# A change to a kernel

A Trainium2 kernel in raw Bass. Each change is traced through the code before it is run; then its result is given, and at the end why.

## The inputs

From the reference program:

~~~python
kernel_name = 'mk_adj_preln_d4_adj_256_5be0ea'
~~~

The reference program's inputs, by name, type and shape:

~~~text
x: float32 [4096, 256]
adj: int32 [4096, 4096]
L0_gnn_W: float32 [256, 256]
L0_gnn_a: float32 [4, 128]
L1_gnn_W: float32 [256, 256]
L1_gnn_a: float32 [512, 1]
L2_gnn_weights: float32 [4, 256, 64]
L2_gnn_biases: float32 [4, 64]
L2_gnn_phis: float32 [4, 128, 1]
L3_gnn_Wq: float32 [256, 256]
L3_gnn_bq: float32 [256]
L3_gnn_Wk: float32 [256, 256]
L3_gnn_bk: float32 [256]
L3_gnn_Wv: float32 [256, 256]
L3_gnn_bv: float32 [256]
~~~

## The kernel

This version passes the check below. Parts that the changes do not touch are left out, as marked.

~~~python
import concourse.bass as bass
from concourse import mybir
from contextlib import ExitStack
F32 = mybir.dt.float32
BF16 = mybir.dt.bfloat16
FP8 = mybir.dt.float8e4
I32 = mybir.dt.int32
I16 = mybir.dt.int16
ALU = mybir.AluOpType
ACT = mybir.ActivationFunctionType
AX = mybir.AxisListType.X
P = 128
N = 4096
D = 256
T = N // P
SLOTS = 24
KT = 10
# ... lines 18 to 37 left out
LAYERS = [Layer(0, 4, 0.2, 1e30), Layer(1, 1, 0.01, 9e15), Layer(2, 4, 0.2, 1e9), Layer(3, 4, None, None)]
# ... lines 39 to 49 left out
def weight_loads(L, io, wx, bx, ab):
# ... lines 51 to 63 left out
    for s in range(2):
        if L.n == 0:
            v = io["a0"][:, 64 * s:64 * s + 64]
        elif L.n == 1:
# ... lines 68 to 73 left out
class Dense:
    def __init__(self, nc, ctx, own, io):
# ... lines 76 to 80 left out
        sb = lambda n, s, d=F32: own.enter_context(nc.sbuf_tensor("d_" + n, s, d))
# ... lines 82 to 143 left out
    def scalar(self, e):
# ... lines 145 to 150 left out
        for L in LAYERS:
# ... lines 152 to 209 left out
    def vector(self, e):
        st, x, h, pr, y = self.st, self.x, self.h, self.pr, self.y
        c16, a16, mk, wx, bx, ab = self.c16, self.a16, self.mk, self.wx, self.bx, self.ab
        ps = self.ps
        ld, v0, a0, p0 = 0, 0, 0, 0
        for L in LAYERS:
# ... lines 216 to 332 left out
    def tensor(self, e):
        ps, c16, a16 = self.ps, self.c16, self.a16
# ... lines 335 to 337 left out
        for L in LAYERS:
# ... lines 339 to 401 left out
class Sparse:
    def __init__(self, nc, ctx, io, ps):
        self.io, self.ps = io, ps
# ... lines 405 to 416 left out
        self.iotas, self.begun, self.signed, self.spanned = sem("iotas"), sem("begun"), sem("signed"), sem("spanned")
        self.split, self.rowed, self.taken, self.listed = sem("split"), sem("rowed"), sem("taken"), sem("listed")
# ... lines 419 to 422 left out
        self.q_proj, self.q0_ok, self.r_ok, self.q1_ok = sem("q_proj"), sem("q0"), sem("r"), sem("q1")
# ... lines 424 to 435 left out
        self.tab_d = [dr(f"tab{L.n}", [N, L.row]) for L in LAYERS]
# ... lines 437 to 461 left out
        with ExitStack() as tables:
# ... lines 463 to 468 left out
            with ExitStack() as own:
                s2 = lambda n, s, d=F32: sb(n, s, d, own)
# ... lines 471 to 483 left out
            with ExitStack() as own:
                s2 = lambda n, s, d=F32: sb(n, s, d, own)
                s2("under", [P, 6 * KT * LAYERS[0].row])
# ... lines 487 to 496 left out
        with ExitStack() as own:
            s2 = lambda n, s, d=F32: sb(n, s, d, own)
            self.gb = s2("gb", [P, LOW + RING * KT * LAYERS[0].row])
# ... lines 500 to 506 left out
            self.own, self.hit, self.missed = s2("own", [P, 2, 20]), s2("hit", [P, 20]), s2("missed", [P, 20])
    def bank(self, b, a=0, n=512):
        return self.ps[:, 512 * b + a:512 * b + a + n]
    def rows(self, L, t, n=1):
# ... lines 511 to 515 left out
    def tiles(self, n):
        return (2 * n, 2 * n + 1) if n < 15 else (n + 15,)
# ... lines 518 to 541 left out
    def s_part(self, U):
        L, z, u = LAYERS[U // (3 * T)], U // 3 % 2, U % 3
# ... lines 544 to 559 left out
    def sp_look(self, e):
# ... lines 561 to 563 left out
        self.sp_weights(e, LAYERS[0])
# ... lines 565 to 611 left out
    def sp_layer(self, e, L, lo, hi):
        if lo == 0:
            self.sp_d0(e, L, 0)
            if L.n < 3:
                e.wait_ge(self.projected, T * (L.n + 1))
                self.sp_weights(e, LAYERS[L.n + 1])
# ... lines 618 to 628 left out
        for n in range(lo, hi):
# ... lines 630 to 638 left out
        if hi == 17:
# ... lines 640 to 671 left out
    def gp_edges(self, e):
# ... lines 673 to 680 left out
        e.iota(self.own[:, 0, :].rearrange("p (t k) -> p t k", t=2), [[P, 2], [0, KT]], base=0, channel_multiplier=0,
               allow_small_or_imprecise_dtypes=True).then_inc(self.iotas)
    def gp_gather(self, e, L, t):
        gb, s = self.rows(L, t), t % L.ring
        if L.n == 0:
            e.wait_ge(self.listed, t // 4 + 1)
# ... lines 687 to 693 left out
    def gp_layer(self, e, L, lo, hi):
        if lo == 0:
# ... lines 696 to 699 left out
            if L.n == 3:
                e.wait_ge(self.q_proj, T)
            for t in range(L.ring):
                self.gp_gather(e, L, t)
        for t in range(2 * lo + L.ring, min(2 * hi + L.ring, T)):
            self.gp_gather(e, L, t)
    def act_look(self, e):
# ... lines 707 to 713 left out
        for q in range(32):
# ... lines 715 to 719 left out
            if r == 0:
# ... lines 721 to 724 left out
                if m:
                    self.act_turned(e, 0, m - 1)
            elif r == 2:
                self.act_turned(e, 0, m - 1)
            else:
                if m:
                    self.act_rows(e, 0, m - 1)
# ... lines 732 to 739 left out
        self.act_turned(e, 0, 15)
        self.act_rows(e, 0, 15)
# ... lines 742 to 757 left out
    def act_edges(self, e):
        e.wait_ge(self.iotas, 1)
        e.wait_ge(self.begun, 1)
        for t in range(T):
            if t > 1:
                e.wait_ge(self.spanned, t - 1)
            e.activation(self.sgn[:, t % 2, :], self.iotaE, ACT.Sign,
                         bias=self.small[:, 7, t:t + 1]).then_inc(self.signed)
    def act_root(self, e, l, m):
        st, t = self.stat, self.tiles(m)
        a, b = t[0] % 2, t[-1] % 2 + 1
        e.wait_ge(self.var_ok, self.norms(l, m) + 1)
        e.activation(st[:, 18 + a:18 + b], st[:, 16 + a:16 + b], ACT.Sqrt).then_inc(self.rooted)
    def act_hidden(self, e, l, m):
        st = self.stat
        e.wait_ge(self.normed, self.norms(l, m) + 1)
        if l == 1:
            if m >= 2:
                old = self.group(self.tiles(m)[0] - 4)
                e.wait_ge(self.tab_out[old % 2], self.stored(1, old))
                e.wait_ge(self.si_ok, self.units(1, m - 1))
        else:
            e.wait_ge(self.turned, self.units(l, m))
        for t in self.tiles(m):
            j = t % 2
            h = self.tbt[:, t % 4, 0:D] if l == 1 else self.hb[:, j, :]
            e.activation(h, self.xs[:, t, :], ACT.Relu, bias=st[:, 22 + j:23 + j],
                         scale=st[:, 20 + j:21 + j]).then_inc(self.hidden)
    def act_turned(self, e, l, m):
        t = (2 * m, 2 * m + 1) if l == 0 else self.tiles(m)
        a, b = t[0] % 2, t[-1] % 2 + 1
        e.wait_ge(self.turned, self.units(l, m) + 1)
        e.wait_ge(self.projected, T * l + t[0])
        if l == 3:
            e.wait_ge(self.q_proj, t[0])
        e.activation(self.hT[:, a:b].rearrange("p j k m -> p (j k m)"), self.bank(6, D * a, D * (b - a)),
                     ACT.Copy).then_inc(self.hT_ok)
    def act_rows(self, e, l, m):
        L = LAYERS[l]
        H = L.heads
        cols = D + 2 * H
        tiles = (2 * m, 2 * m + 1) if l == 0 else self.tiles(m)
        if l == 3:
            for t in tiles:
                kv = self.tb[:, 512 * (t % 2):512 * (t % 2) + 512]
                e.wait_ge(self.projected, T * 3 + t + 1)
                if t >= 2:
                    e.wait_ge(self.tab_out[t % 2], self.stored(3, t - 2))
                else:
                    e.wait_ge(self.tab_out[0], self.stored(2, 16))
                    e.wait_ge(self.tab_out[1], self.stored(2, 15))
                e.activation(kv, self.bank(7), ACT.Copy).then_inc(self.tabbed)
                e.wait_ge(self.tabbed, T * 3 + t + 1)
                e.dma_start(self.tab_d[3][P * t:P * t + P, :], kv, allow_slow_non_contiguous=True
                            ).then_inc(self.tab_out[t % 2], 16)
            return
        if m >= 2:
            if l != 1:
                old = m - 2 if l == 0 else self.group(tiles[0] - 4)
                e.wait_ge(self.tab_out[old % 2], self.stored(l, old))
            e.wait_ge(self.si_ok, self.units(l, m - 1))
        for t in tiles:
            e.wait_ge(self.projected, T * l + t + 1)
            if l == 1:
                e.activation(self.hw(m)[:, t % 2, :], self.bank(7, 0, D), ACT.Copy)
                e.activation(self.tbt[:, t % 4, D:cols], self.bank(7, D, 2 * H), ACT.Copy).then_inc(self.tabbed)
            else:
                e.activation(self.tbt[:, t % 4, 0:cols], self.bank(7, 0, cols), ACT.Copy).then_inc(self.tabbed)
        e.wait_ge(self.tabbed, T * l + tiles[-1] + 1)
        a = tiles[0] % 4
        e.dma_start(self.tab_d[l].rearrange("(t p) d -> p t d", p=P)[:, tiles[0]:tiles[-1] + 1, 0:D + H],
                    self.tbt[:, a:a + len(tiles), 0:D + H],
                    allow_slow_non_contiguous=True).then_inc(self.tab_out[m % 2], 16)
    def act_q0(self, e, m):
        t = self.tiles(m)
        a, b = t[0] % 2, t[-1] % 2 + 1
        e.wait_ge(self.q_proj, t[-1] + 1)
        e.wait_ge(self.q_st, 16 * m)
        e.activation(self.qs[:, a:b, 0:D], self.bank(0, D * a, D * (b - a)).rearrange("p (j d) -> p j d", d=D), ACT.Copy,
                     scale=0.125).then_inc(self.q0_ok)
    def hw(self, m):
        return self.tmp[:, 1 + m % 2, :].rearrange("p (j d) -> p j d", j=2)
    def act_q1(self, e, m):
        t = self.tiles(m)
        a, b = t[0] % 2, t[-1] % 2 + 1
        e.wait_ge(self.r_ok, m + 1)
        e.activation(self.qs[:, a:b, D:2 * D], self.qr[:, a:b], ACT.Copy).then_inc(self.q1_ok)
    def act_onehot(self, e, L, t):
# ... lines 846 to 851 stand in the diff
            many, k0 = self.many(U)
            for i in range(many):
                m = e.activation(self.s_part(U)[:, i, :], self.count[:], ACT.Square,
                                 bias=self.irel[:, t, k0 + i:k0 + i + 1], scale=-1.0)
            m.then_inc(self.apart)
        for U in range(3 * g, 3 * g + 3):
            e.wait_ge(self.apart, (U if L.n == 0 else U - 6 * T) + 1)
            e.activation(self.s_part(U), self.s_part(U), ACT.Relu, bias=self.ones[:, 0:1], scale=-4.0).then_inc(self.S_ok)
    def act_exp_elu(self, e, t):
        e.wait_ge(self.ex_in, t + 1)
        e.activation(self.em, self.em, ACT.Exp).then_inc(self.ex_out)
    def act_double(self, e, n):
        w = 4 * len(self.tiles(n))
        raw = self.sc[:, 0:KT * w].rearrange("p (k n) -> p k n", k=KT)
        twice = self.sc2[:, 0:2 * HC * w].rearrange("p (k s n) -> p k s n", k=HC, s=2)
        e.wait_ge(self.dotted, 5 * (self.tiles(n)[-1] + 1))
        e.wait_ge(self.turned_raw, 51 + n)
        for s in range(2):
            m = e.activation(twice[:, :, s, :], raw[:, 4 * s:4 * s + HC, :], ACT.Copy)
        m.then_inc(self.raw_ok)
    def act_exp(self, e, L, n):
        H, G, tiles = L.heads, 17 * L.n + n, self.tiles(n)
        c = len(tiles)
        pt = self.bank(2, 0, HC * 2 * c * H).rearrange("p (k s t h) -> p k s t h", k=HC, s=2, t=c)
        e.wait_ge(self.back, G + 1)
        if L.n == 1:
            to = self.pw[:, n % 2, 0:KT * c].rearrange("p (k t h) -> p k t h", k=KT, t=c)
            if n >= 2:
                e.wait_ge(self.S_ok, 3 * (T + self.tiles(n - 1)[0]))
            for s in range(2):
                e.activation(to[:, 5 * s:5 * s + 5], pt[:, s:s + 5, s], ACT.Exp).then_inc(self.p_ok)
            return
        to = self.p_bank(L, n)
        if n:
            e.wait_ge(self.weighed, 96 * max(L.n - 1, 0) + 3 * tiles[0])
        e.activation(to[:, 0:5], pt[:, 0:5, 0], ACT.Exp)
        e.activation(to[:, 5:10], pt[:, 1:6, 1], ACT.Exp).then_inc(self.p_ok)
        if L.n == 3:
            for t in range(c):
                to = self.tile_p(L, tiles[t])
                e.activation(to[:, 0:5], pt[:, 0:5, 0, t], ACT.Exp)
                m = e.activation(to[:, 5:10], pt[:, 1:6, 1, t], ACT.Exp)
        else:
            to = self.pair_p(L, n)
            e.activation(to[:, 0:5], pt[:, 0:5, 0], ACT.Exp)
            m = e.activation(to[:, 5:10], pt[:, 1:6, 1], ACT.Exp)
        m.then_inc(self.p_ok)
# ... lines 899 to 990 stand in the diff
        if L.n == 3:
            b = bx[0:1, 0:3 * D]
            e.tensor_copy(self.bs[0:1, :], b).then_inc(self.v)
            e.wait_ge(self.v, vs.up())
            e.tensor_tensor(b, b, self.bs[0:1, :], ALU.subtract).then_inc(self.v)
            e.wait_ge(self.v, vs.up())
            e.tensor_copy(self.bias_part(1), b).then_inc(self.bs_ok)
            e.wait_ge(self.bs_ok, 1)
            e.tensor_tensor(b, b, self.bias_part(1), ALU.subtract).then_inc(self.v)
            e.wait_ge(self.v, vs.up())
            e.tensor_copy(self.bias_part(2), b).then_inc(self.bs_ok)
            return
        ab = tmp[:, 0, :].rearrange("p (s n) -> p s n", s=2)
        prod = tmp[:, 1, :].rearrange("p (k n) -> p k n", k=2)
        for s in (1, 0):
            dst = D + (H if s == 0 else 0)
            e.tensor_tensor(prod, wx[:, :, 0:D], wide(ab[:, s, :], 1, 2), ALU.mult).then_inc(self.v)
            e.wait_ge(self.v, vs.up())
            e.tensor_reduce(wx[:, :, dst:dst + H], prod.rearrange("p k (h d) -> p k h d", h=H), AX,
                            ALU.add).then_inc(self.v)
            e.wait_ge(self.v, vs.up())
            if L.n == 2:
                e.tensor_tensor(prod[0:1, 0, :], bx[0:1, 0:D], ab[0:1, s, :], ALU.mult).then_inc(self.v)
                e.wait_ge(self.v, vs.up())
                e.tensor_reduce(bx[0:1, dst:dst + H], prod[0:1, 0, :].rearrange("p (h d) -> p h d", h=H), AX,
                                ALU.add).then_inc(self.v)
                e.wait_ge(self.v, vs.up())
        e.nop().then_inc(self.w_ok)
    def bias_part(self, n):
        return self.tmp[0:1, n, 0:384].bitcast(BF16)
    def vec_stats(self, e, t):
# ... lines 1022 to 1024 left out
    def vec_var(self, e, l, m):
        st, vs, t = self.stat, self.vs, self.tiles(m)
        mv = st[:, 12:16].rearrange("p (j s) -> p j s", j=2)
        a, b = t[0] % 2, t[-1] % 2 + 1
        e.wait_ge(self.v, vs.n)
        for j in range(a, b):
            e.bn_aggr(mv[:, j, :], st[:, 6 * j:6 * j + 6]).then_inc(self.v)
            vs.up()
        e.wait_ge(self.v, vs.n)
        e.tensor_scalar(st[:, 16 + a:16 + b], mv[:, a:b, 1], EPS, None, ALU.add).then_inc(self.var_ok)
    def vec_norm(self, e, l, m):
        st, vs, t = self.stat, self.vs, self.tiles(m)
        mv = st[:, 12:16].rearrange("p (j s) -> p j s", j=2)
        a, b = t[0] % 2, t[-1] % 2 + 1
        e.wait_ge(self.rooted, self.norms(l, m) + 1)
        e.wait_ge(self.hidden, T * l + t[0])
        e.reciprocal(st[:, 20 + a:20 + b], st[:, 18 + a:18 + b]).then_inc(self.v)
        e.wait_ge(self.v, vs.up())
        e.scalar_tensor_tensor(st[:, 22 + a:22 + b], mv[:, a:b, 0], -1.0, st[:, 20 + a:20 + b], ALU.mult,
                               ALU.mult).then_inc(self.normed)
    def vec_si(self, e, l, m):
        L, vs = LAYERS[l], self.vs
        tiles = (2 * m, 2 * m + 1) if l == 0 else self.tiles(m)
        H, a, c, t0 = L.heads, tiles[0] % 4, len(tiles), tiles[0]
        src = self.tbt[:, a:a + c, D + H:D + 2 * H]
        si = [self.si3[:, t0:t0 + c, n, 0:H] for n in range(3)]
        r = self.sr[:, 0:c * H].rearrange("p (j h) -> p j h", j=c)
        e.wait_ge(self.tabbed, T * l + tiles[-1] + 1)
        e.tensor_copy(si[0], src).then_inc(self.v)
        e.wait_ge(self.v, vs.up())
        e.tensor_tensor(r, src, si[0], ALU.subtract).then_inc(self.v)
        e.wait_ge(self.v, vs.up())
        e.tensor_copy(si[1], r).then_inc(self.v)
        e.wait_ge(self.v, vs.up())
        if l == 1:
            x = self.xs[:, t0:t0 + c, :]
            e.tensor_tensor(x, x, self.hw(m)[:, t0 % 2:t0 % 2 + c], ALU.add)
        e.tensor_tensor(si[2], r, si[1], ALU.subtract).then_inc(self.si_ok)
    def vec_r(self, e, m):
        t = self.tiles(m)
        a, b = t[0] % 2, t[-1] % 2 + 1
        e.wait_ge(self.q0_ok, m + 1)
        e.scalar_tensor_tensor(self.qr[:, a:b], self.bank(0, D * a, D * (b - a)).rearrange("p (j d) -> p j d", d=D), 0.125,
                               self.qs[:, a:b, 0:D], ALU.mult, ALU.subtract).then_inc(self.r_ok)
    def vec_q2(self, e, m):
        t = self.tiles(m)
        a, b = t[0] % 2, t[-1] % 2 + 1
        e.wait_ge(self.q1_ok, m + 1)
        e.tensor_tensor(self.qs[:, a:b, 2 * D:3 * D], self.qr[:, a:b], self.qs[:, a:b, D:2 * D],
                        ALU.subtract).then_inc(self.q2_ok)
    def vec_look(self, e):
# ... lines 1076 to 1079 left out
        self.vec_weights(e, LAYERS[0])
        for s in range(9):
            if s < 8:
                self.vec_norm4(e, s)
            if s:
                self.vec_words(e, s - 1)
                self.vec_si(e, 0, 2 * s - 2)
                self.vec_decode(e, s - 1)
                if s < 8:
                    self.vec_si(e, 0, 2 * s - 1)
# ... lines 1090 to 1092 left out
        self.vec_si(e, 0, 15)
# ... lines 1094 to 1210 left out
    def vec_span(self, e, t):
        sm = self.small
        e.wait_ge(self.signed, t + 1)
        e.scalar_tensor_tensor(self.ST[:, t, :], self.iotaE, sm[:, 6, t:t + 1], self.sgn[:, t % 2, :], ALU.is_lt,
                               ALU.is_equal, saturate=False).then_inc(self.spanned)
    def vec_edges(self, e):
# ... lines 1217 to 1232 left out
        for g in range(8):
# ... lines 1234 to 1250 left out
            e.tensor_scalar(self.idx[:, 4 * g:4 * g + 4, :].rearrange("p t k -> p (t k)"), self.jv[:], -1.0, 0.0,
                            ALU.add, ALU.max).then_inc(self.listed)
# ... lines 1253 to 1264 left out
    def vec_scores(self, e, L, n):
        vs, H, G, tiles = self.vs, L.heads, 17 * L.n + n, self.tiles(n)
# ... lines 1267 to 1288 left out
    def vec_dots(self, e, t):
        L, n = LAYERS[3], self.group(t)
# ... lines 1291 to 1309 left out
    def vec_shift(self, e, L, n):
        vs, G = self.vs, 17 * L.n + n
        rows = 2 * len(self.tiles(n)) * L.heads
        pc = self.ps[0:rows, 1024:1024 + HE]
        F, d0 = self.F[0:rows, :], self.d0[0:rows, G % 2, :]
        e.wait_ge(self.turned_raw, G + 1)
        e.wait_ge(self.d0_in[G % 2], 16 * (G // 2 + 1))
        if G:
            e.wait_ge(self.back, G)
        e.tensor_tensor_scan(F, d0[:, 0:HE], pc, SEG, ALU.add, ALU.max).then_inc(self.v)
        e.wait_ge(self.v, vs.up())
        e.tensor_tensor_scan(F[:, ::-1], d0[:, HE:0:-1], F[:, ::-1], SEG, ALU.add, ALU.max).then_inc(self.v)
        e.wait_ge(self.v, vs.up())
        e.tensor_tensor(F, pc, F, ALU.subtract).then_inc(self.shifted)
    def vec_mutual(self, e, n):
        vs, L, tiles = self.vs, LAYERS[0], self.tiles(n)
        t0, c = tiles[0], len(tiles)
        g16 = self.rows(L, t0, c).rearrange("p t k w -> p (t k) w").bitcast(I16)
        theirs = g16[:, :, 2 * (D + 4):2 * (D + 4) + SLOTS]
        met = self.met[:, 0:KT * c * SLOTS].rearrange("p (c s) -> p c s", s=SLOTS)
        irel = self.irel[:, t0:t0 + c, :].rearrange("p t k -> p (t k)")
        own, hit = self.own[:, 1, 0:KT * c], self.hit[:, 0:KT * c]
        e.wait_ge(self.iotas, 5)
        e.scalar_tensor_tensor(own, irel, float(P * t0), self.own[:, 0, 0:KT * c], ALU.add, ALU.add).then_inc(self.v)
        e.wait_ge(self.v, vs.up())
        e.wait_ge(self.lists_out, 16)
        e.tensor_tensor(met, theirs, wide(own, 2, SLOTS), ALU.is_equal).then_inc(self.v)
        e.wait_ge(self.v, vs.up())
        e.tensor_reduce(hit, met, AX, ALU.add).then_inc(self.v)
        e.wait_ge(self.v, vs.up())
        e.scalar_tensor_tensor(hit, hit, -1.0, irel, ALU.add, ALU.mult).then_inc(self.v)
        e.wait_ge(self.v, vs.up())
        e.reduce_sum(self.missed[:, n:n + 1], hit, AX).then_inc(self.v)
        vs.up()
# ... lines 1344 to 1351 left out
        t, S, (many, k0) = U // 3 % T, self.s_part(U), self.many(U)
# ... lines 1353 to 1377 left out
    def vec_finish(self, e, L, t):
# ... lines 1379 to 1393 left out
            e.tensor_scalar(em, y[:], 0.0, None, ALU.min).then_inc(self.ex_in)
            e.scalar_tensor_tensor(x, y[:], 0.0, x, ALU.max, ALU.add).then_inc(self.v)
            e.wait_ge(self.v, vs.up())
            e.wait_ge(self.ex_out, t + 1)
            e.scalar_tensor_tensor(x, em, -1.0, x, ALU.add, ALU.add).then_inc(self.x_new)
        else:
            e.tensor_tensor(x, x, y[:], ALU.add).then_inc(self.x_new)
        e.wait_ge(self.x_new, T * max(L.n - 1, 0) + t + 1)
    def vec_spread(self, e, L, n):
        for t in self.tiles(n):
            if L.n == 1:
                for U in range(3 * (T + t), 3 * (T + t) + 3):
                    self.vec_onehot(e, L, U)
            else:
                self.vec_weigh(e, L, t)
    def vec_done(self, e, L, t):
        self.vec_finish(e, L, t)
        self.vec_stats(e, t)
    def vec_layer(self, e, L, lo, hi):
        l = L.n + 1
        if lo == 0:
            if L.n == 1:
                self.vec_symmetric(e)
                e.tensor_copy(self.ramp(), self.count[:]).then_inc(self.ruler)
            if L.n < 3:
                self.vec_weights(e, LAYERS[l])
                self.vec_scores(e, L, 0)
            else:
                self.vec_dots(e, 0)
                self.vec_dots(e, 1)
            self.vec_shift(e, L, 0)
            if L.n == 0:
# ... lines 1426 to 1503 stand in the diff
            s, r, m = q // 4, q % 4, q // 2
            e.wait_ge(self.conv, q + 1)
            if r == 0:
                e.wait_ge(self.keyed, 2 * s)
                for j in range(4):
                    e.matmul(self.bank(j, 0, 9 * T), self.onesb[0:1, :], self.wrow[:], start=True, stop=False)
            for b in range(8):
                for j in range(4):
                    a = 9 * (8 * r + b)
                    x = e.matmul(self.bank(j, a, 9), self.a8[:, q % 2, b, P * j:P * j + P], self.bits[:], start=False,
                                 stop=(8 * r + b == T - 1))
            x.then_inc(self.piled)
            if r % 2:
                self.pe_hidden(e, 0, m)
            elif m:
                self.pe_project(e, 0, m - 1)
            if q == 19:
                w = self.wx[:, :, GW:GW + 2 * D]
                e.wait_ge(self.squared, 1)
                for c in range(2):
                    x = e.matmul(self.bank(5)[0:1, :], self.ones[:, 0:1], w[:, c, :], start=(c == 0), stop=(c == 1))
                x.then_inc(self.normsq)
        self.pe_project(e, 0, 15)
        e.wait_ge(self.ruled, 1)
        e.wait_ge(self.worded, 8)
        e.matmul(self.bank(0, 0, T), self.tmp[:, 0, 0:P], self.deg[:], start=True, stop=True)
        e.matmul(self.bank(0, T, T), self.ones[:], self.deg[:], start=True, stop=True).then_inc(self.offset)
        e.wait_ge(self.voted, 1)
        e.matmul(self.bank(0, 64, 1)[0:1, :], self.stat[:, 63:64], self.ones[:, 0:1], start=True,
                 stop=True).then_inc(self.votes)
    def pe_edges(self, e):
        e.wait_ge(self.split, 1)
        e.wait_ge(self.tabbed, T)
        for g in range(8):
# ... lines 1538 to 1540 left out
            for j in range(4):
                t = 4 * g + j
                e.wait_ge(self.spanned, t + 1)
# ... lines 1544 to 1548 left out
        e.wait_ge(self.listed, 8)
        for k in range(KT):
            m = e.transpose(self.ps[0:T, P * k:P * k + P], self.irel[:, :, k], self.ident[:])
        m.then_inc(self.rel_t)
        e.wait_ge(self.irt_ok, 1)
    def pe_hidden(self, e, l, m):
        tiles = (2 * m, 2 * m + 1) if l == 0 else self.tiles(m)
        e.wait_ge(self.hidden, T * l + tiles[-1] + 1)
        e.wait_ge(self.hT_ok, self.units(l, m))
        for t in tiles:
            h = self.tbt[:, t % 4, 0:D] if l == 1 else self.hb[:, t % 2, :]
            for k in range(2):
                x = e.transpose(self.bank(6, D * (t % 2) + P * k, P), h[:, P * k:P * k + P], self.ident[:])
        x.then_inc(self.turned)
    def pe_project(self, e, l, m):
        cols = D + 2 * LAYERS[l].heads
        e.wait_ge(self.hT_ok, self.units(l, m) + 1)
        if m == 0:
            if l == 3:
                e.wait_ge(self.bs_in, 32)
            else:
                e.wait_ge(self.w_ok, l + 1)
        for t in (2 * m, 2 * m + 1) if l == 0 else self.tiles(m):
            j = t % 2
            e.wait_ge(self.tabbed, T * l + t)
            a, b = (D, 3 * D) if l == 3 else (0, cols)
            o = self.bank(7, 0, b - a)
            for k in range(2):
                x = e.matmul(o, self.hT[:, j, k, :], self.wx[:, k, a:b], start=(k == 0), stop=(k == 1 and l < 2))
            if l == 2:
                x = e.matmul(o, self.ones[0:1, :], self.bx[0:1, a:b], start=False, stop=True)
            if l == 3:
# ... lines 1581 to 1587 stand in the diff
            for k in range(2):
                e.matmul(o, self.hT[:, j, k, :], self.wx[:, k, 0:D], start=(k == 0), stop=False)
            e.matmul(o, self.onesb[:], self.bs[:, 0:D], start=False, stop=True).then_inc(self.q_proj)
    def pe_expand(self, e, L, n):
        H, tiles = L.heads, self.tiles(n)
        c = len(tiles)
        sx = self.bank(3, 0, 3 * KT * c * H)
        e.wait_ge(self.si_ok, min(n, 15) + 1 if L.n == 0 else self.units(L.n, n) + 1)
        for t in range(c):
            for k in range(KT):
                o = 3 * (k * c * H + t * H)
                m = e.matmul(sx[:, o:o + 3 * H].rearrange("p (s h) -> p s h", s=3),
                             self.ST[:, tiles[t], P * k:P * k + P], self.si3[:, tiles[t], :, 0:H], start=True, stop=True)
        m.then_inc(self.expanded)
    def pe_expand_q(self, e, x):
        t, c = x // 5, x % 5
        if c == 0:
            e.wait_ge(self.q_in[t % 2], 16 * (t // 2 + 1))
        if x >= 3:
            e.wait_ge(self.q_mul, x - 2)
        for i in range(2):
            for s in range(3):
                k = 2 * c + i
                m = e.matmul(self.bank((0, 6, 7)[x % 3], D * i, D), self.ST[:, t, P * k:P * k + P],
                             self.qs[:, t % 2, D * s:D * s + D], start=(s == 0), stop=(s == 2))
        m.then_inc(self.q_exp)
    def pe_turn(self, e, L, n):
        G, rows = 17 * L.n + n, 2 * len(self.tiles(n)) * L.heads
        pc = self.ps[0:rows, 1024:1024 + HE]
        twice = self.sc2[:, 0:HC * rows].rearrange("p (k n) -> p k n", k=HC)
        e.wait_ge(self.raw_ok, G + 1)
        e.wait_ge(self.p_ok, 2 * G)
        for k in range(HC):
            m = e.transpose(pc[:, P * k:P * k + P], twice[:, k, :], self.ident[:])
        m.then_inc(self.turned_raw)
    def pe_turn_back(self, e, L, n):
        G, rows = 17 * L.n + n, 2 * len(self.tiles(n)) * L.heads
        pt, F = self.bank(2, 0, HC * rows), self.F[0:rows, :]
        e.wait_ge(self.shifted, G + 1)
        for k in range(HC):
            m = e.transpose(pt[:, rows * k:rows * (k + 1)], F[:, P * k:P * k + P], self.ident[0:rows, 0:rows])
        m.then_inc(self.back)
    def pe_add(self, e, L, U):
        t, u, S = U // 3 % T, U % 3, self.s_part(U)
        g, (many, k0) = U // 3, self.many(U)
        o, _, _ = self.out_bank(L, t)
        lo = D - 4 if L.n == 3 else 0
        g4 = self.rows(L, t)
        if L.n == 1:
            e.wait_ge(self.ones_ok, self.group(t) + 1)
        else:
            e.wait_ge(self.weighed, 96 * max(L.n - 1, 0) + 3 * t + u + 1)
            e.wait_ge(self.p_ok, 2 * (17 * L.n + self.group(t) + 1))
        e.wait_ge(self.S_ok, U + 1)
        if u == 0 and g >= 2:
            e.wait_ge(self.evac, g - 1)
        for i in range(many):
            k = k0 + i
            m = e.matmul(o, S[:, i, :], g4[:, 0, k, lo:lo + o.shape[1]], start=(k == 0), stop=(k == KT - 1))
# ... lines 1647 to 1653 stand in the diff
                e.matmul(self.bank(2, 0, 1)[0:1, :], self.missed[:, 17:18], self.ones[:, 0:1], start=True,
                         stop=True).then_inc(self.met_sum)
                e.wait_ge(self.sym_ok, 1)
            if L.n == 3:
                e.wait_ge(self.tabbed, 4 * T)
                e.wait_ge(self.r_ok, 17)
                for x in range(13):
                    self.pe_expand_q(e, x)
            else:
                self.pe_expand(e, L, 0)
            self.pe_turn(e, L, 0)
            self.pe_turn_back(e, L, 0)
# ... lines 1666 to 1713 stand in the diff
            self.pe_q(e, m)
    def pe_tile(self, e, L, t):
        U = 3 * (T * L.n + t)
        for i in range(3):
            self.pe_add(e, L, U + i)
    def pe_last_group(self, e, L, n):
        U, x = 3 * (T * L.n + 2 * n), 5 * (2 * n + 3)
        for i in range(6):
            self.pe_add(e, L, U + i)
            if 1 <= i <= 2:
                self.pe_expand_q(e, x + 2 + i)
            if n == 14 and i == 1:
                self.pe_turn(e, L, 15)
        if n == 14:
            self.pe_turn_back(e, L, 15)
            return
        for i in range(5, 8):
            self.pe_expand_q(e, x + i)
        self.pe_turn(e, L, n + 1)
        self.pe_turn_back(e, L, n + 1)
        for i in range(8, 13):
            self.pe_expand_q(e, x + i)
SPLIT = 4
def program(nc, x, adj, W0, a0, W1, a1, weights, biases, phis, Wq, bq, Wk, bk, Wv, bv, out):
    io = dict(x=x, adj=adj, W0=W0, a0=a0, W1=W1, a1=a1, weights=weights, biases=biases, phis=phis,
              Wq=Wq, bq=bq, Wk=Wk, bk=bk, Wv=Wv, bv=bv, out=out)
    with ExitStack() as ctx:
        ps = ctx.enter_context(nc.psum_tensor("ps", [P, 4096], F32))
        with ExitStack() as own:
            general = Dense(nc, ctx, own, io)
            general.ps = [ps[:, 512 * n:512 * n + 512] for n in range(8)]
        halt = ctx.enter_context(nc.semaphore("halt"))
        s = Sparse(nc, ctx, io, ps)
        L0, L1, L2, L3 = LAYERS
# ... lines 1748 to 1865 left out
~~~

## The check

Each version is built for the chip and then run in the instruction-level simulator with its race detector on. The run must end, and the outputs must be finite and agree with the reference within bounds. A version can fail by a data race, a semaphore race, a deadlock, NaN or inf, wrong values, a read of memory that it has not written, or a refusal by the build. The simulator fills memory that was never written with NaN and refuses most reads of bytes that still belong to an earlier tile.

## Change 1, to the kernel above

~~~diff
--- before.py
+++ after.py
@@ -846,6 +846,8 @@
         g = T * L.n + t
         if t == 0 and L.n == 0:
             e.wait_ge(self.lists_out, 16)
+            e.wait_ge(self.spanned, T)
+            e.wait_ge(self.listed, 8)
         if g >= 2:
             e.wait_ge(self.agg, g - 1)
         for U in range(3 * g, 3 * g + 3):
@@ -899,92 +901,78 @@
     def act_exp_table(self, e):
         e.activation(self.idle[:], self.ones[0:1, 0:1], ACT.Exp)
     def act_layer(self, e, L, lo, hi):
-        l = L.n + 1
         if lo == 0:
+            if L.n in (0, 3):
+                self.act_onehot(e, L, 0)
+                self.act_onehot(e, L, 1)
             if L.n == 3:
                 self.act_double(e, 0)
             self.act_exp(e, L, 0)
-        for n in range(lo, min(hi, 14 if L.n < 3 else 15)):
+        for n in range(lo, hi):
             if L.n == 3:
-                self.act_onehot(e, L, 2 * n)
-                if n == 14:
-                    self.act_double(e, 15)
-                self.act_onehot(e, L, 2 * n + 1)
-                if n < 14:
-                    self.act_double(e, n + 1)
-                self.act_exp(e, L, n + 1)
-                continue
+                self.act_last_step(e, n)
+            elif n < 15:
+                self.act_step(e, L, n)
+            else:
+                self.act_end(e, L, n)
+    def act_step(self, e, L, n):
+        l = L.n + 1
+        if n:
+            self.act_hidden(e, l, n - 1)
+            if L.n == 2 and n > 1:
+                self.act_q1(e, n - 2)
+        if L.n == 0:
+            self.act_exp_elu(e, 2 * n)
+            self.act_onehot(e, L, 2 * n + 2)
+        if n:
+            self.act_turned(e, l, n - 1)
+        self.act_exp(e, L, n + 1)
+        if L.n == 0:
+            self.act_exp_elu(e, 2 * n + 1)
+        self.act_root(e, l, n)
+        if n:
+            self.act_rows(e, l, n - 1)
+            if L.n == 2:
+                self.act_q0(e, n - 1)
+        if L.n == 0:
+            self.act_onehot(e, L, 2 * n + 3)
+    def act_end(self, e, L, n):
+        l = L.n + 1
+        self.act_hidden(e, l, n - 1)
+        if L.n == 2:
+            self.act_q1(e, n - 2)
+        if n == 15:
+            self.act_exp_table(e)
+            self.act_turned(e, l, 14)
             if L.n == 0:
-                self.act_onehot(e, L, 2 * n)
-                self.act_exp_elu(e, 2 * n)
-            if n:
-                self.act_hidden(e, l, n - 1)
-                if L.n == 2 and n > 1:
-                    self.act_q1(e, n - 2)
-            if L.n == 0:
-                self.act_onehot(e, L, 2 * n + 1)
-            if n:
-                self.act_turned(e, l, n - 1)
-            self.act_exp(e, L, n + 1)
-            if L.n == 0:
-                self.act_exp_elu(e, 2 * n + 1)
-            self.act_root(e, l, n)
-            if n:
-                self.act_rows(e, l, n - 1)
-                if L.n == 2:
-                    self.act_q0(e, n - 1)
-        if hi < 17:
+                self.act_exp_elu(e, 30)
+            self.act_rows(e, l, 14)
+            if L.n == 2:
+                self.act_q0(e, 14)
+            self.act_exp(e, L, 16)
+            self.act_root(e, l, 15)
             return
-        if L.n == 3:
-            self.act_double(e, 16)
-            self.act_onehot(e, L, 30)
-            self.act_onehot(e, L, 31)
-            self.act_exp(e, L, 16)
-            return
-        self.act_hidden(e, l, 13)
-        if L.n == 2:
-            self.act_q1(e, 12)
-        self.act_turned(e, l, 13)
-        self.act_rows(e, l, 13)
-        if L.n == 2:
-            self.act_q0(e, 13)
-        if L.n == 0:
-            self.act_onehot(e, L, 28)
-            self.act_onehot(e, L, 29)
-            self.act_exp_elu(e, 28)
-            self.act_exp_elu(e, 29)
-        self.act_root(e, l, 14)
-        self.act_exp_table(e)
-        self.act_hidden(e, l, 14)
-        self.act_turned(e, l, 14)
-        self.act_exp(e, L, 15)
-        self.act_rows(e, l, 14)
-        if L.n == 2:
-            self.act_q1(e, 13)
-            self.act_q0(e, 14)
-        if L.n == 0:
-            self.act_onehot(e, L, 30)
-            self.act_exp_elu(e, 30)
-        self.act_exp(e, L, 16)
-        if L.n == 2:
-            self.act_q1(e, 14)
-        self.act_root(e, l, 15)
-        if L.n == 0:
-            self.act_onehot(e, L, 31)
-        self.act_hidden(e, l, 15)
         self.act_turned(e, l, 15)
         if L.n == 0:
             self.act_exp_elu(e, 31)
         self.act_root(e, l, 16)
+        self.act_hidden(e, l, 16)
         self.act_rows(e, l, 15)
-        self.act_hidden(e, l, 16)
         self.act_turned(e, l, 16)
         self.act_rows(e, l, 16)
         if L.n == 2:
-            self.act_q0(e, 15)
-            self.act_q1(e, 15)
-            self.act_q0(e, 16)
-            self.act_q1(e, 16)
+            for m in (15, 16):
+                self.act_q0(e, m)
+                self.act_q1(e, m)
+    def act_last_step(self, e, n):
+        L = LAYERS[3]
+        if n < 15:
+            self.act_onehot(e, L, 2 * n + 2)
+        if n < 16:
+            self.act_double(e, n + 1)
+            self.act_exp(e, L, n + 1)
+        if n < 15:
+            self.act_onehot(e, L, 2 * n + 3)
     def vec_weights(self, e, L):
         wx, bx, tmp, vs, H = self.wx, self.bx, self.tmp, self.vs, L.heads
         e.wait_ge(self.w_in, 16 * sum(LOADS[0:L.n + 1]))
@@ -1426,78 +1414,60 @@
                 self.vec_mutual(e, 0)
             if L.n == 3:
                 self.vec_dots(e, 2)
-        for n in range(lo, min(hi, 14)):
-            self.vec_spread(e, L, n)
-            if L.n == 3:
-                self.vec_dots(e, 2 * n + 3)
-                self.vec_finish(e, L, 2 * n)
-                self.vec_finish(e, L, 2 * n + 1)
-                self.vec_shift(e, L, n + 1)
-                self.vec_dots(e, 2 * n + 4)
-                continue
-            if n:
-                self.vec_norm(e, l, n - 1)
-            if n > 1 and L.n == 2:
-                self.vec_r(e, n - 2)
+        for n in range(lo, hi):
+            if L.n < 3:
+                self.vec_step(e, L, n)
+            elif n < 14:
+                self.vec_last_step(e, n)
+        if L.n == 3:
+            self.vec_last_end(e)
+    def vec_step(self, e, L, n):
+        l, t = L.n + 1, self.tiles(n)
+        own = self.vec_q2 if L.n == 2 else lambda e, m: self.vec_si(e, l, m)
+        self.vec_spread(e, L, n)
+        if n:
+            self.vec_norm(e, l, n - 1)
+        if n > 1 and L.n == 2:
+            self.vec_r(e, n - 2)
+        if n < 16:
             self.vec_scores(e, L, n + 1)
-            self.vec_done(e, L, 2 * n)
+        self.vec_done(e, L, t[0])
+        if n < 16:
             self.vec_shift(e, L, n + 1)
             if L.n == 0:
                 self.vec_mutual(e, n + 1)
-            self.vec_done(e, L, 2 * n + 1)
-            self.vec_var(e, l, n)
-            if n > 1:
-                self.vec_q2(e, n - 2) if L.n == 2 else self.vec_si(e, l, n - 2)
-        if hi < 17:
-            return
-        if L.n == 3:
-            self.vec_spread(e, L, 14)
-            self.vec_dots(e, 31)
-            self.vec_shift(e, L, 15)
-            self.vec_finish(e, L, 28)
-            self.vec_finish(e, L, 29)
-            self.vec_spread(e, L, 15)
-            self.vec_shift(e, L, 16)
-            self.vec_finish(e, L, 30)
-            self.vec_spread(e, L, 16)
-            self.vec_finish(e, L, 31)
-            return
-        own = self.vec_q2 if L.n == 2 else lambda e, m: self.vec_si(e, l, m)
-        self.vec_norm(e, l, 13)
-        if L.n == 2:
-            self.vec_r(e, 12)
+        if len(t) == 2:
+            self.vec_done(e, L, t[1])
+        self.vec_var(e, l, n)
+        if n == 16:
+            self.vec_norm(e, l, 16)
+        if n > 1:
+            own(e, n - 2)
+        if n == 16:
+            for m in (15, 16):
+                if L.n == 2:
+                    self.vec_r(e, m)
+                own(e, m)
+    def vec_last_step(self, e, n):
+        L = LAYERS[3]
+        self.vec_spread(e, L, n)
+        self.vec_dots(e, 2 * n + 3)
+        self.vec_finish(e, L, 2 * n)
+        self.vec_finish(e, L, 2 * n + 1)
+        self.vec_shift(e, L, n + 1)
+        self.vec_dots(e, 2 * n + 4)
+    def vec_last_end(self, e):
+        L = LAYERS[3]
         self.vec_spread(e, L, 14)
-        self.vec_done(e, L, 28)
-        self.vec_done(e, L, 29)
-        self.vec_var(e, l, 14)
-        own(e, 12)
-        self.vec_norm(e, l, 14)
-        self.vec_scores(e, L, 15)
+        self.vec_dots(e, 31)
         self.vec_shift(e, L, 15)
-        if L.n == 0:
-            self.vec_mutual(e, 15)
-        if L.n == 2:
-            self.vec_r(e, 13)
+        self.vec_finish(e, L, 28)
+        self.vec_finish(e, L, 29)
         self.vec_spread(e, L, 15)
-        own(e, 13)
-        self.vec_scores(e, L, 16)
-        if L.n == 2:
-            self.vec_r(e, 14)
         self.vec_shift(e, L, 16)
-        self.vec_done(e, L, 30)
-        self.vec_var(e, l, 15)
+        self.vec_finish(e, L, 30)
         self.vec_spread(e, L, 16)
-        self.vec_norm(e, l, 15)
-        if L.n == 0:
-            self.vec_mutual(e, 16)
-        own(e, 14)
-        self.vec_done(e, L, 31)
-        self.vec_var(e, l, 16)
-        self.vec_norm(e, l, 16)
-        for m in (15, 16):
-            if L.n == 2:
-                self.vec_r(e, m)
-            own(e, m)
+        self.vec_finish(e, L, 31)
     def pe_look(self, e):
         e.wait_ge(self.copied, 4)
         for q in range(32):
@@ -1581,7 +1551,7 @@
                 x = e.matmul(o, self.onesb[:], self.bs[:, a:b], start=False, stop=True)
             x.then_inc(self.projected)
     def pe_q(self, e, m):
-        e.wait_ge(self.r_ok, m)
+        e.wait_ge(self.r_ok, min(m, 15))
         for t in self.tiles(m):
             j = t % 2
             o = self.bank(0, D * j, D)
@@ -1647,7 +1617,6 @@
         if u == 2:
             m.then_inc(self.agg)
     def pe_layer(self, e, L, lo, hi):
-        l = L.n + 1
         if lo == 0:
             if L.n == 1:
                 e.wait_ge(self.missed_ok, 1)
@@ -1666,48 +1635,38 @@
             if L.n == 3:
                 for x in range(13, 18):
                     self.pe_expand_q(e, x)
-        for n in range(lo, min(hi, 14)):
-            if L.n == 3:
+        for n in range(lo, hi):
+            if L.n < 3:
+                self.pe_step(e, L, n)
+            elif n < 15:
                 self.pe_last_group(e, L, n)
-                continue
-            self.pe_expand(e, L, n + 1)
-            self.pe_tile(e, L, 2 * n)
-            if n:
-                self.pe_hidden(e, l, n - 1)
-            self.pe_turn(e, L, n + 1)
-            self.pe_tile(e, L, 2 * n + 1)
-            self.pe_turn_back(e, L, n + 1)
-            if n:
-                self.pe_table(e, l, n - 1)
-        if hi < 17:
-            return
         if L.n == 3:
-            self.pe_last_group(e, L, 14)
             self.pe_turn(e, L, 16)
             self.pe_tile(e, L, 30)
             self.pe_turn_back(e, L, 16)
             self.pe_tile(e, L, 31)
+    def pe_step(self, e, L, n):
+        l, t = L.n + 1, self.tiles(n)
+        if n == 16:
+            self.pe_hidden(e, l, 15)
+            self.pe_tile(e, L, 31)
+            self.pe_table(e, l, 15)
+            self.pe_hidden(e, l, 16)
+            self.pe_table(e, l, 16)
             return
-        self.pe_expand(e, L, 15)
-        self.pe_hidden(e, l, 13)
-        self.pe_table(e, l, 13)
-        self.pe_tile(e, L, 28)
-        self.pe_tile(e, L, 29)
-        self.pe_turn(e, L, 15)
-        self.pe_hidden(e, l, 14)
-        self.pe_turn_back(e, L, 15)
-        self.pe_expand(e, L, 16)
-        self.pe_table(e, l, 14)
-        self.pe_tile(e, L, 30)
-        self.pe_turn(e, L, 16)
-        self.pe_turn_back(e, L, 16)
-        self.pe_tile(e, L, 31)
-        self.pe_hidden(e, l, 15)
-        self.pe_project(e, l, 15)
-        self.pe_hidden(e, l, 16)
-        if L.n == 2:
-            self.pe_q(e, 15)
-        self.pe_table(e, l, 16)
+        self.pe_expand(e, L, n + 1)
+        self.pe_tile(e, L, t[0])
+        if n:
+            self.pe_hidden(e, l, n - 1)
+        self.pe_turn(e, L, n + 1)
+        if n == 15:
+            self.pe_table(e, l, 14)
+            self.pe_turn_back(e, L, 16)
+            return
+        self.pe_tile(e, L, t[1])
+        self.pe_turn_back(e, L, n + 1)
+        if n:
+            self.pe_table(e, l, n - 1)
     def pe_table(self, e, l, m):
         self.pe_project(e, l, m)
         if l == 3:
~~~

### Trace

1. The hunks in order:
- `act_onehot`: two waits added at L0 tile 0 (`spanned`, `listed`).
- `act_layer`: split into `act_step`, `act_end` and `act_last_step`. One-hot building moves a group ahead in L0 and L3 (`s_part`, `agg`, `apart`, `S_ok`), and the exp, root, rows and q orders change at the tail.
- `vec_layer`: split into `vec_step`, `vec_last_step` and `vec_last_end`. The `hi < 17` return goes.
- `pe_q`: the wait becomes `r_ok >= min(m, 15)` (PSUM bank 0).
- `pe_layer`: split into `pe_step`, with a new tail order. The `hi < 17` return goes. `pe_last_group` is not in the diff.

2. Added waits. `vec_span` increments `spanned` once per tile, and `vec_edges` runs `for g in range(8)` with `.then_inc(self.listed)`, so 32 and 8 are reachable counts. The left-out program lines presumably place the edges before layer 0. What `s_part` aliases is left out, so whether these waits cover every earlier user of those bytes cannot be settled.

3. L0 one-hot ahead by a group. `act_step` n calls `act_exp_elu(2n)`, then `act_onehot(2n+2)`, which needs `agg >= 2n+1`, that is, tile 2n aggregated.
- n=0: `agg >= 1`. `ex_in` for tile 0 comes out of `vec_done(0)`, after PE tile 0. PE reaches tile 0 with `S_ok` 3 from the prologue one-hots.
- n=7: one-hot 16 needs 15, which is tile 14, the first tile of PE step 7. Before that tile PE has only `pe_expand(8)`.
- n=14: one-hot 30 needs 29, which is tile 28, also the first tile of its step.

`pe_step` does `pe_tile(t[0])` before `pe_turn(n+1)`, so no wait on ACT's later work stands in front of tile 2n. One-hot 2n+3 needs tile 2n+1, which `act_exp_elu(2n+1)` already implies. L0 closes.

4. Tail for l = 1 to 3, groups 15 and 16.
- PE step 15: expand 16, tile 30, hidden 14, turn 16, table 14, back 16.
- ACT end 15: hidden 14, turned 14, rows 14, exp 16, root 15.
- VectorE step 15: spread 15, norm 14, scores 16, done 30, shift 16, var 15.

Norm 14 precedes hidden 14, and scores 16 precede turn 16. Rows 14 needs project 14, which comes after turn 16, and exp 16 needs back 16. These line up.
- Step 16: norm 15 feeds hidden 15, then PE hidden 15 and tile 31, then done 31, root 16, norm 16 and hidden 16.

For l=1, `act_hidden(16)` waits for unit 14's `vec_si`, issued by `own(e, 14)` after norm 16, and norm 16 does not need hidden 16. No cycle appears.

5. `pe_q(16)` now waits only for `r_ok >= 15`. Tile 30 occupies bank 0 columns 0 to 255 and tile 31 columns 256 to 511. `act_q0(15)` needs `q_proj >= 31`, so it may read the first half while PE writes the second. Is that overlap ordered? `act_rows(16)` puts ACT after `projected` for tile 31, but PE's `pe_q(16)` follows that same event, so nothing orders the two. The Trainium skill's PSUM page says two engines in one bank and quadrant collide even at disjoint columns. The bytes are disjoint, though, and ACT has a copy, a `tabbed` wait and a DMA issue ahead of its read. This is a possible conflict, depending on timing and on how the checker counts banks.

6. The `hi < 17` returns. `vec_last_end` and PE's closing L3 lines now run on every layer-3 call. Whether layer 3 is ever called with `hi = 4` is in the left-out program, so this stays undecided.

7. L3 on ACT. The new step is:
`if n < 15: self.act_onehot(e, L, 2 * n + 2)`
`if n < 16: self.act_double(e, n + 1)`, then `act_exp(n+1)`, then `act_onehot(2 * n + 3)`.
Formerly the last one-hot before `act_double(n+1)` was for tile 2n+1 (at n=14, for tile 2n), whose gate is two tiles back. Now it is for tile 2n+2, gated by
`if g >= 2: e.wait_ge(self.agg, g - 1)`, with g = 96 + 2n + 2. The threshold is 96 + 2n + 1, so PE must have finished tile 2n of L3.

8. Does PE finish tile 2n before it needs `act_double(n+1)`?
- n=0: `pe_last_group(0)` runs i = 0 to 5, with `pe_turn(1)` after the loop. Tile 0 increments `agg` to 97 at i=2. ACT's one-hot 2 needs 97, so it passes, and double 1 then serves the turn.
- n=7: one-hot 16 needs 111. Tile 14 brings `agg` from 110 to 111 at i=2, and `pe_turn(8)` comes after i=5. Passes.
- n=13: one-hot 28 needs 123. Tile 26 gives it, and `pe_turn(14)` follows the loop. Passes.
- n=14: `if n == 14 and i == 1: self.pe_turn(e, L, 15)`. The turn sits between i=1 and i=2.

9. The n=14 case with numbers. After group 13, tiles 0 to 27 of L3 are done, so `agg` = 96 + 28 = 124. Tile 28's increment is under `if u == 2`, which is i=2. At i=1 PE enters `pe_turn(15)`: G = 51 + 15 = 66, so it waits `raw_ok >= 67`.

In L3 `raw_ok` comes from `m.then_inc(self.raw_ok)` in `act_double`, once per call. Doubles 0 to 14 follow one per group of the first 51, giving 66. The 67th is `act_double(15)`, which sits in `act_last_step(14)` after `act_onehot(30)`.

`act_onehot(30)` has g = 126 and waits `agg >= 125`. PE holds `agg` at 124 until i=2.

10. Can anything else break that circle? `agg` is incremented in `pe_add` on PE's stream, and PE is parked in front of i=2. ACT is parked at a wait in its own program order, so it cannot reach the double. VectorE's printed L3 code increments neither `raw_ok` nor `agg`: `vec_scores` is not called for L3, and `vec_dots` feeds `dotted`. Its body is partly left out, but `act_double` itself waits on `dotted` before supplying `raw_ok`. A stray extra increment would also have disturbed the counts of the passing code.

The removed ACT order at n=14 was one-hot 28, double 15, one-hot 29. One-hot 28 needed only 123, already reached, which is why PE's early turn was served. The turn at i=1 stayed while the one-hot in front of the double moved ahead by two tiles.

11. Ranking. The circle between PE at `pe_turn(15)` (`raw_ok` 67) and ACT at `act_onehot(30)` (`agg` 125) in layer 3 holds on every schedule. The bank-0 overlap of step 5 comes earlier in time but is only possible, on disjoint columns. The repeated L3 endings of step 6 are undecided. The run is expected to stop in layer 3 at group 14.

Verdict before the run: it deadlocks (chance of passing: 4 in 100).

### Result

The version failed with a data race.

~~~text
PsumBankConflict: PSUM bank conflict (core 0): Activation READ(ps) and the earlier PE WRITE(ps) both use PSUM bank 0, partitions 0-31, and nothing orders them: the earlier instruction is PE instruction #4916 and engine Activation is only synchronized with PE instructions through #4913.
Prior Instruction I-24289 :  PE Matmult out=[dt.float32@ps_set+256:[[4096, 128], [1, 256]]] in=[dt.bfloat16@s_bs_set:[[768, 3], [1, 256]], dt.bfloat16@s_onesb_set:[[128, 3], [1, 128]]] start_tensor_calc=False stop_tensor_calc=True tile_size=(32, 128) tile_position=(0, 0)  update:S[s_q_proj]++1
Current Instruction I-6896 : ACT Activation wait:S[s_q_st]>=240 out=[dt.bfloat16@s_qs_set:[[1536, 128], [1, 256]]] in=[dt.float32@ps_set:[[4096, 128], [1, 256]], 0, 0.125, 0] func=ActivationFunctionType.Copy  update:S[s_q0]++1
~~~

## Trying a fix

Step 5 found it: PE #4916, writing `ps_set+256` before `s_q_proj`, is `pe_q(16)`; the read waiting `s_q_st` >= 240 is `act_q0(15)`. Restoring `r_ok >= m` supplies the order. Step 9's circle needs `act_double` ahead of the one-hot; step 6's endings need `hi == 17`.

~~~diff
--- before.py
+++ after.py
@@ -967,8 +967,9 @@
     def act_last_step(self, e, n):
         L = LAYERS[3]
+        if n < 16:
+            self.act_double(e, n + 1)
         if n < 15:
             self.act_onehot(e, L, 2 * n + 2)
         if n < 16:
-            self.act_double(e, n + 1)
             self.act_exp(e, L, n + 1)
         if n < 15:
@@ -1420,5 +1421,5 @@
             elif n < 14:
                 self.vec_last_step(e, n)
-        if L.n == 3:
+        if L.n == 3 and hi == 17:
             self.vec_last_end(e)
     def vec_step(self, e, L, n):
@@ -1552,5 +1553,5 @@
             x.then_inc(self.projected)
     def pe_q(self, e, m):
-        e.wait_ge(self.r_ok, min(m, 15))
+        e.wait_ge(self.r_ok, m)
         for t in self.tiles(m):
             j = t % 2
@@ -1641,5 +1642,5 @@
             elif n < 15:
                 self.pe_last_group(e, L, n)
-        if L.n == 3:
+        if L.n == 3 and hi == 17:
             self.pe_turn(e, L, 16)
             self.pe_tile(e, L, 30)
~~~

`r_ok >= 16` follows `vec_r(15)`, hence `act_q0(15)`; that needs only projections PE issues before `pe_q(16)`, so no circle forms. At n=14 `act_double(15)` waits for dots and turns already served, raises `raw_ok` to 67, and PE then brings `agg` to 125 for one-hot 30. Layer 3 has not been run to its end: an alias of `s_part` with bytes used late in layer 2 is the main remaining risk. Chance of passing: 77 in 100.

The patched version passed the check.

It was not run on a chip. The try says that `act_q0(15)` needs only projections; it also waits for `q_st`, whose stores are left out, and stands behind `act_turned(16)`, whose transposes PE issues before `pe_q(16)`. Restoring `r_ok >= m` cures the overlap and gives up the change's looser wait at group 16. The swap puts one-hot 2n+2 behind `act_double(n + 1)` in every step up to n=14, though the traced circle arises only at n=14. The `hi == 17` guards guess at left-out calls; neither they nor the swap was tested alone.

## Why change 1 failed

The rule, from the message and the Trainium skill's PSUM page, is that two engines in one bank and quadrant must be ordered, even on disjoint columns. Before the change `e.wait_ge(self.r_ok, m)` held PE until `vec_r(15)`, which comes only after ACT's read has raised `q0_ok`. `vec_r(15)` reads the same half of bank 0, so the lowered wait left that read unordered against `pe_q(16)` too. On a chip the run could go wrong too: the page says that such an overlap raises `PSUM_COLLISION` and mostly gives colliding readers wrong data.

The trace in hindsight. Step 5 named the exact pair and cited the right rule, then demoted it as "a possible conflict, depending on timing", because the columns differ and ACT has work ahead of the read. The check asks whether anything orders the pair, and step 5 had already found that nothing does.

Step 11 then ranked it below the layer-3 circle, although layer 2's tail runs first. Its expected stop in layer 3 and its verdict of a deadlock were false: the run failed with the race in layer 2's tail.

The circle of steps 8 to 10 recounts correctly, given one `raw_ok` per group in the first three layers, whose lines are left out, and is likely a true second fault. No run showed it: the race ended the first run, and the patched version puts `act_double(15)` in front of one-hot 30.

To carry over. When a wait that kept one engine's PSUM access behind another engine's is lowered, look for another wait that orders every pair of accesses by two engines in that bank and quadrant, disjoint columns included. A pair that nothing orders counts as a fault, however much work stands in front of it.
